# A change to a kernel

A Trainium2 kernel in Tile. Each change is traced through the code before it is run; then its result is given, and at the end why.

## The inputs

From the reference program:

~~~python
kernel_name = 'mk_gnn_resnorm_d2_gnn_r16_d9120f'
def setup_inputs(seed: int=0):
    np.random.seed(seed)
    _w = jnp.asarray
    def _rec_inputs():
        import jax
        import jax.numpy as jnp
        _gk = jax.random.key(seed)
        x = -0.0003713 + 1 * jax.random.normal(jax.random.fold_in(_gk, 1), (6250, 256), jnp.float32)
        src = jax.random.randint(jax.random.fold_in(_gk, 2), (100000,), 0, 6250, jnp.int32)
        dst = jnp.minimum((6250 * jax.random.uniform(jax.random.fold_in(_gk, 3), (100000,)) ** 2.0).astype(jnp.int32), 99999)
        _o = jnp.argsort(dst, stable=True)
        src = src[_o]
        dst = dst[_o]
        edge_type_8 = jax.random.randint(jax.random.fold_in(_gk, 12), (100000,), 0, 8, jnp.int32)
        return (x, src, dst, edge_type_8)
    x, src, dst, edge_type_8 = _rec_inputs()
    def _L0_gnn_setup():
        import jax, jax.numpy as jnp
        import numpy as np
        N, E, D, R, L = (3125, 15625, 256, 8, 3)
        key = jax.random.key(seed)
        k = jax.random.split(key, 7)
        scale = 1.0 / np.sqrt(D)
        x = jax.random.normal(k[0], (N, D), dtype=jnp.float32)
        edge_index = jax.random.randint(k[1], (2, E), 0, N, dtype=jnp.int64)
        edge_type = jax.random.randint(k[2], (E,), 0, R, dtype=jnp.int64)
        W_rel = jax.random.normal(k[3], (L, R, D, D), dtype=jnp.float32) * scale
        W_root = jax.random.normal(k[4], (L, D, D), dtype=jnp.float32) * scale
        bias = jax.random.normal(k[5], (L, D), dtype=jnp.float32) * 0.02
        return {'x': x, 'edge_index': edge_index, 'edge_type': edge_type, 'W_rel': W_rel, 'W_root': W_root, 'bias': bias}
    _L0_gnn_all = _L0_gnn_setup()
    _L0_gnn_in = {k: v for k, v in _L0_gnn_all.items() if k in ('W_rel', 'W_root', 'bias')}
    del _L0_gnn_all
    def _L1_gnn_setup():
        import jax, jax.numpy as jnp
        import numpy as np
        N, IN_CH, HEADS, OUT_CH, E = (3125, 256, 4, 64, 50000)
        key = jax.random.key(seed)
        k1, k2, k3, k4, k5 = jax.random.split(key, 5)
        x = jax.random.normal(k1, (N, IN_CH), dtype=jnp.float32)
        edge_index = jax.random.randint(k2, (2, E), 0, N, dtype=jnp.int64)
        bw = float(np.sqrt(6.0 / (IN_CH + HEADS * OUT_CH)))
        ba = float(np.sqrt(6.0 / (HEADS + OUT_CH)))
        weight = jax.random.uniform(k3, (IN_CH, HEADS * OUT_CH), jnp.float32, -bw, bw)
        attn_l = jax.random.uniform(k4, (HEADS, OUT_CH), jnp.float32, -ba, ba)
        attn_r = jax.random.uniform(k5, (HEADS, OUT_CH), jnp.float32, -ba, ba)
        return {'x': x, 'edge_index': edge_index, 'weight': weight, 'attn_l': attn_l, 'attn_r': attn_r}
    _L1_gnn_all = _L1_gnn_setup()
    _L1_gnn_in = {k: v for k, v in _L1_gnn_all.items() if k in ('weight', 'attn_l', 'attn_r')}
    del _L1_gnn_all
    return {'x': x, 'src': src, 'dst': dst, 'edge_type_8': edge_type_8, 'L0_gnn_W_rel': _L0_gnn_in['W_rel'], 'L0_gnn_W_root': _L0_gnn_in['W_root'], 'L0_gnn_bias': _L0_gnn_in['bias'], 'L1_gnn_weight': _L1_gnn_in['weight'], 'L1_gnn_attn_l': _L1_gnn_in['attn_l'], 'L1_gnn_attn_r': _L1_gnn_in['attn_r']}
~~~

## The kernel

This version passes the check below.

~~~python
import math
from contextlib import ExitStack
import concourse.bass as bass
import concourse.tile as tile
from concourse import bass_isa, mybir
from concourse.bass import ds
from concourse.masks import make_identity
from concourse._compat import with_exitstack
F32 = mybir.dt.float32
I32 = mybir.dt.int32
AF = mybir.ActivationFunctionType
ALU = mybir.AluOpType
AX = mybir.AxisListType
PSUM = bass.MemoryType.PSUM
DRAM = bass.MemoryType.DRAM
DVE = mybir.EngineType.DVE
P = 128
EPS = 1e-5
GT = 4
NS = (4, 3)
PAD = 32
MARGIN = 800
AHEAD = 4
LEAD = 6
GWIN = 256
GK = 8
GCW = 512
class Plan:
    def __init__(self, N, E, R):
        self.N, self.E = N, E
        self.NT = (N + P - 1) // P
        self.T = (E + P - 1) // P
        self.CH = (self.T + P - 1) // P
        self.W = []
        for c in range(self.CH):
            f = min(1.0, (c + 1) * P * P / E)
            step = 2.0 * N * f / E
            self.W.append(min(PAD, math.ceil(P * step + 5 * math.sqrt(P) * step + 2)))
        self.WMAX = max(self.W)
        self.TM = min(range(self.T // 2 - 16, self.T // 2 + 16),
                      key=lambda t: (len(self.shared(t)), abs(t - self.T / 2)))
    def reach(self, tiles):
        return {j for t in tiles for j in range(self.touched(t)[0], self.touched(t)[1] + 1)}
    def shared(self, tm):
        return self.reach(range(tm)) & self.reach(range(tm, self.T))
    def order(self):
        g = [list(range(k, min(k + GT, self.T))) for k in range(0, self.T, GT)][::-1]
        a = [[t for t in k if t >= self.TM] for k in g if k[-1] >= self.TM]
        b = [[t for t in k if t < self.TM] for k in g if k[0] < self.TM]
        n = max(1, len(b) - LEAD)
        seq, k = [], 0
        for i, g in enumerate(b):
            while k < len(a) and k * n <= i * len(a):
                seq.append((0, a[k]))
                k += 1
            seq.append((1, g))
        return seq + [(0, g) for g in a[k:]]
    def high(self, t):
        return max(self.N * ((P * (t + 1) + MARGIN) / self.E) ** 2, 127.0)
    def low(self, t):
        return self.N * (max(0.0, P * t - MARGIN) / self.E) ** 2 - 1.0
    def touched(self, t):
        hi = self.high(t)
        return (max(0, math.floor((self.low(t) - 1) / P)),
                0 if hi == 127.0 else min(self.NT - 1, math.floor((hi + 1) / P)))
@with_exitstack
def kernel_body(
    ctx: ExitStack,
    tc: tile.TileContext,
    x: bass.AP,
    src: bass.AP,
    dst: bass.AP,
    edge_type: bass.AP,
    w_rel: bass.AP,
    w_root: bass.AP,
    bias: bass.AP,
    weight: bass.AP,
    attn_l: bass.AP,
    attn_r: bass.AP,
    out: bass.AP,
):
    nc = tc.nc
    N, D = x.shape
    E = src.shape[0]
    L, R = w_rel.shape[0], w_rel.shape[1]
    H, DH = attn_l.shape
    KC = D // P
    pl = Plan(N, E, R)
    NT, T, CH, WMAX = pl.NT, pl.T, pl.CH, pl.WMAX
    LAST = N - (NT - 1) * P
    assert R * WMAX * KC <= 512 and E >= NT * P and NT <= P
    const = ctx.enter_context(tc.tile_pool(name="const", bufs=1))
    dram = ctx.enter_context(tc.tile_pool(name="dram", bufs=1, space=DRAM))
    xs = [x] + [dram.tile([N, D], F32, name=f"x{l}") for l in range(1, L)]
    flag = const.tile([1, 1], I32, name="flag")
    fast(tc, const, pl, x, xs, src, dst, edge_type, w_rel, w_root, bias, weight,
         attn_l, attn_r, out, flag)
    bad = nc.values_load(flag[0:1, 0:1], min_val=0, max_val=4 * T)
    with tc.If(bad > 0):
        general(tc, x, src, dst, edge_type, w_rel, w_root, bias, weight, attn_l, attn_r, out)
def fast(tc, const, pl, x, xs, src, dst, edge_type, w_rel, w_root, bias, weight,
         attn_l, attn_r, out, flag):
    nc = tc.nc
    N, D = x.shape
    E = src.shape[0]
    L, R = w_rel.shape[0], w_rel.shape[1]
    H, DH = attn_l.shape
    KC = D // P
    NT, T, CH, WMAX = pl.NT, pl.T, pl.CH, pl.WMAX
    KR = KC * R
    with ExitStack() as top:
        tab = top.enter_context(tc.tile_pool(name="tab", bufs=1))
        ident = tab.tile([P, P], F32, name="ident")
        idx = tab.tile([P, CH * P], I32, name="idx")
        key = tab.tile([P, CH * P], F32, name="key")
        pos = tab.tile([1, CH * P], I32, name="pos")
        iota_p = tab.tile([P, 1], F32, name="iota_p")
        eps = tab.tile([P, 1], F32, name="eps")
        bias_b = tab.tile([P, L, D], F32, name="bias_b")
        w1x = tab.tile([P, KC, D + 2 * H], F32, name="w1x")
        altab = tab.tile([P, NT, H], F32, name="altab")
        psi = top.enter_context(tc.tile_pool(name="psi", bufs=1, space=PSUM))
        iota = psi.tile([P, R * WMAX], F32, name="iota")
        dram = top.enter_context(tc.tile_pool(name="lanes", bufs=1, space=DRAM))
        lane = dram.tile([NT * P], I32, name="lane")
        with tc.tile_pool(name="ps_p", bufs=2, space=PSUM) as ps_p:
            tables(tc, pl, ps_p, src, dst, edge_type, ident, idx, key, pos, iota, iota_p,
                   lane, flag, R, H)
        y = dram.tile([NT * P, D], F32, name="y")
        with ExitStack() as s:
            wp = s.enter_context(tc.tile_pool(name="wp", bufs=2))
            sp = s.enter_context(tc.tile_pool(name="sp", bufs=1))
            mp = s.enter_context(tc.tile_pool(name="mp", bufs=8))
            op = s.enter_context(tc.tile_pool(name="op", bufs=AHEAD + 2))
            xp = s.enter_context(tc.tile_pool(name="xp", bufs=3))
            ps_w = s.enter_context(tc.tile_pool(name="ps_w", bufs=5, space=PSUM))
            ps_d = s.enter_context(tc.tile_pool(name="ps_d", bufs=1, space=PSUM))
            ps_t = s.enter_context(tc.tile_pool(name="ps_t", bufs=1, space=PSUM))
            S = [sp.tile([P, KR, n * P + PAD], F32, name=f"S{f}") for f, n in enumerate(NS)]
            hold = {j: sp.tile([P, KR, P], F32, name=f"hold{j}") for j in sorted(pl.shared(pl.TM))}
            nc.vector.memset(eps, EPS)
            for t in S:
                nc.scalar.memzero(t)
            nc.sync.dma_start(bias_b, bias.rearrange("l d -> (l d)").partition_broadcast(P))
            fold_weights(tc, xp, w1x, weight, attn_l, attn_r)
            def load_w(l):
                wr = wp.tile([P, KC, R, D], F32, name="wr")
                wo = wp.tile([P, KC, D], F32, name="wo")
                for k in range(KC):
                    nc.scalar.dma_start(
                        wr[:, k], w_rel[l, :, k * P:(k + 1) * P, :].rearrange("r p e -> p r e"))
                    nc.scalar.dma_start(wo[:, k], w_root[l, k * P:(k + 1) * P, :])
                return wr, wo
            groups = pl.order()
            ready = {}
            for i, (f, g) in enumerate(groups):
                for j in pl.reach(g):
                    ready[f, j] = i
            with tc.manual_schedule():
                nxt = load_w(0)
                for l in range(L):
                    wr, wo = nxt
                    if l + 1 < L:
                        nxt = load_w(l + 1)
                    layer(tc, pl, l, l == L - 1, groups, ready, S, hold, idx, key, pos, iota, ident,
                          wr, wo, bias_b, x, xs, eps, w1x, altab, y,
                          mp, op, xp, ps_w, ps_d, ps_t, H)
        attention(tc, pl, lane, dst, idx, iota_p, ident, eps, w1x, altab, y, out, H)
def tables(tc, pl, ps_t, src, dst, edge_type, ident, idx, key, pos, iota, iota_p, lane, flag,
           R, H):
    nc = tc.nc
    E, NT, T, CH, WMAX = pl.E, pl.NT, pl.T, pl.CH, pl.WMAX
    TF = E // P
    with tc.tile_pool(name="prep", bufs=1) as prep:
        make_identity(nc, ident)
        row = prep.tile([P, R * WMAX], F32, name="row")
        nc.gpsimd.iota(row, pattern=[[1, R * WMAX]], base=0, channel_multiplier=0,
                       allow_small_or_imprecise_dtypes=True)
        nc.gpsimd.iota(iota_p, pattern=[[0, 1]], base=0, channel_multiplier=1,
                       allow_small_or_imprecise_dtypes=True)
        tn = prep.tile([P, CH], F32, name="tn")
        nc.gpsimd.iota(tn, pattern=[[P, CH]], base=0, channel_multiplier=1,
                       allow_small_or_imprecise_dtypes=True)
        nc.scalar.copy(iota, row)
        raw, flt = [], []
        for i, (a, eng) in enumerate(((src, nc.sync), (dst, nc.scalar), (edge_type, nc.sync))):
            r = prep.tile([P, CH, P], I32, name=f"raw{i}")
            nc.vector.memset(r[:, CH - 1], 0)
            n = TF - (CH - 1) * P
            if n:
                eng.dma_start(r[:n, CH - 1],
                              a[(CH - 1) * P * P:TF * P].rearrange("(p k) -> p k", k=P))
            if TF < T:
                eng.dma_start(r[n:n + 1, CH - 1], a[E - P:E].unsqueeze(0))
            if CH > 1:
                for c0, c1 in ((CH - 2, CH - 1), (0, CH - 2)):
                    if c1 > c0:
                        eng.dma_start(r[:, c0:c1], a[c0 * P * P:c1 * P * P].rearrange(
                            "(c p k) -> p c k", p=P, k=P))
            raw.append(r)
            flt.append(prep.tile([P, CH, P], F32, name=f"flt{i}"))
        sf, df, tf = flt
        parts = [(max(0, CH - 2), CH)]
        while parts[-1][0]:
            parts.append((max(0, parts[-1][0] - 4), parts[-1][0]))
        def turned(o, f, c0, c1):
            pt = ps_t.tile([P, 4 * P], F32, name="pt")
            for c in range(c0, c1):
                nc.tensor.transpose(pt[:, (c - c0) * P:(c - c0 + 1) * P], f[:, c], ident)
            nc.vector.tensor_copy(o[:, c0 * P:c1 * P], pt[:, :(c1 - c0) * P])
        for c0, c1 in parts:
            nc.vector.tensor_copy(sf[:, c0:c1], raw[0][:, c0:c1])
            turned(idx, sf, c0, c1)
        wm = prep.tile([P, CH], F32, name="wm")
        for c in range(CH):
            nc.vector.memset(wm[:, c:c + 1], float(pl.W[c] - 1))
        lim = float(pl.N) / float(E) ** 2
        most = prep.tile([P, CH], F32, name="most")
        nc.vector.tensor_scalar(most, tn, float(P), float(P + MARGIN), op0=ALU.mult, op1=ALU.add)
        nc.vector.tensor_tensor(most, most, most, ALU.mult)
        nc.vector.tensor_scalar(most, most, lim, float(P - 1), op0=ALU.mult, op1=ALU.max)
        nc.vector.tensor_tensor(most, most, wm, ALU.subtract)
        least = prep.tile([P, CH], F32, name="least")
        nc.vector.tensor_scalar(least, tn, float(P), float(-MARGIN), op0=ALU.mult, op1=ALU.add)
        nc.vector.tensor_scalar(least, least, 0.0, None, op0=ALU.max)
        nc.vector.tensor_tensor(least, least, least, ALU.mult)
        nc.vector.tensor_scalar(least, least, lim, -1.0, op0=ALU.mult, op1=ALU.add)
        nc.vector.tensor_scalar(least, least, 0.0, None, op0=ALU.max)
        lo = prep.tile([P, CH], F32, name="lo")
        hi = prep.tile([P, CH], F32, name="hi")
        posf = prep.tile([P, CH], F32, name="posf")
        qt = prep.tile([P, CH], F32, name="qt")
        at = prep.tile([P, CH], F32, name="at")
        def remainder(o, c0, c1, n):
            nc.vector.tensor_copy(o, at[:, c0:c1])
            for k in range(1, (NT - 1) // n + 1):
                nc.vector.tensor_scalar(qt[:, c0:c1], at[:, c0:c1], float(k * n * P),
                                        float(-n * P), op0=ALU.is_ge, op1=ALU.mult)
                nc.vector.tensor_tensor(o, o, qt[:, c0:c1], ALU.add)
        def place(o, c0, c1):
            m0, m1 = pl.TM // P, (pl.TM + P - 1) // P
            if min(c1, m1) > c0:
                remainder(o[:, c0:min(c1, m1)], c0, min(c1, m1), NS[1])
            if c1 > max(c0, m1):
                remainder(o[:, max(c0, m1):c1], max(c0, m1), c1, NS[0])
            if m0 < m1 and c0 <= m0 < c1:
                up = prep.tile([P, 1], F32, name="up")
                m = prep.tile([P, 1], F32, name="m")
                remainder(up, m0, m1, NS[0])
                nc.vector.tensor_scalar(m, tn[:, m0:m1], float(pl.TM) - 0.5, None, op0=ALU.is_gt)
                nc.vector.tensor_tensor(up, up, o[:, m0:m1], ALU.subtract)
                nc.vector.scalar_tensor_tensor(o[:, m0:m1], up, m, o[:, m0:m1],
                                               op0=ALU.mult, op1=ALU.add)
        for c0, c1 in parts:
            nc.vector.tensor_copy(df[:, c0:c1], raw[1][:, c0:c1])
            nc.scalar.copy(tf[:, c0:c1], raw[2][:, c0:c1])
            nc.vector.tensor_reduce(lo[:, c0:c1], df[:, c0:c1], AX.X, ALU.min)
            nc.vector.tensor_tensor(
                sf[:, c0:c1], df[:, c0:c1],
                lo[:, c0:c1].unsqueeze(2).to_broadcast([P, c1 - c0, P]), ALU.subtract)
            for c in range(c0, c1):
                nc.vector.scalar_tensor_tensor(sf[:, c], tf[:, c], float(pl.W[c]), sf[:, c],
                                               op0=ALU.mult, op1=ALU.add)
            turned(key, sf, c0, c1)
            nc.vector.tensor_tensor(at[:, c0:c1], lo[:, c0:c1], least[:, c0:c1], ALU.max)
            nc.vector.tensor_tensor(at[:, c0:c1], at[:, c0:c1], most[:, c0:c1], ALU.min)
            place(posf, c0, c1)
            pr = ps_t.tile([P, 4 * P], F32, name="pt")
            for c in range(c0, c1):
                nc.tensor.matmul(pr[0:1, (c - c0) * P:(c - c0 + 1) * P], posf[:, c:c + 1], ident,
                                 start=True, stop=True)
            nc.vector.tensor_copy(pos[0:1, c0 * P:c1 * P], pr[0:1, :(c1 - c0) * P])
        if TF < T:
            nc.vector.memset(key[:P - (E - TF * P), T - 1:T], -1.0)
        lane_i = prep.tile([P, P], I32, name="lane_i")
        nc.vector.tensor_scalar(lane_i, raw[0][:, 0], P - 1, None, op0=ALU.bitwise_and)
        nc.sync.dma_start(lane.rearrange("(t k) -> t k", k=P), lane_i[:NT])
        nc.vector.tensor_reduce(hi, df, AX.X, ALU.max)
        a = prep.tile([P, CH], F32, name="a")
        b = prep.tile([P, CH], F32, name="b")
        bad = prep.tile([P, CH], F32, name="bad")
        nc.vector.tensor_tensor(a, hi, lo, ALU.subtract)
        nc.vector.tensor_tensor(bad, a, wm, ALU.is_gt)
        nc.vector.tensor_tensor(a, lo, most, ALU.is_gt)
        nc.vector.tensor_tensor(bad, bad, a, ALU.add)
        nc.vector.tensor_tensor(a, least, lo, ALU.is_gt)
        nc.vector.tensor_tensor(bad, bad, a, ALU.add)
        nc.vector.tensor_scalar(a, hi, float(P) - 0.5, None, op0=ALU.is_gt)
        nc.vector.tensor_scalar(b, tn, float(NT) - 0.5, None, op0=ALU.is_lt)
        nc.vector.tensor_tensor(a, a, b, ALU.mult)
        nc.vector.tensor_tensor(bad, bad, a, ALU.add)
        nc.vector.tensor_scalar(b, tn, float(T) - 0.5, None, op0=ALU.is_lt)
        nc.vector.tensor_tensor(bad, bad, b, ALU.mult)
        tot = prep.tile([P, 1], F32, name="tot")
        one = prep.tile([P, P], F32, name="one")
        nc.vector.memset(one, 1.0)
        nc.vector.tensor_reduce(tot, bad, AX.X, ALU.add)
        pf = ps_t.tile([P, 4 * P], F32, name="pt")
        nc.tensor.matmul(pf[:, 0:1], one, tot, start=True, stop=True)
        nc.vector.tensor_copy(flag, pf[0:1, 0:1])
def fold_weights(tc, xp, w1x, weight, attn_l, attn_r):
    nc = tc.nc
    D = weight.shape[0]
    H, DH = attn_l.shape
    KC = D // P
    nc.sync.dma_start(w1x[:, :, :D], weight.rearrange("(k p) e -> p k e", p=P))
    with tc.tile_pool(name="fold", bufs=1) as fp:
        for i, a in enumerate((attn_r, attn_l)):
            ab = fp.tile([P, D], F32, name="ab")
            pr = fp.tile([P, KC, D], F32, name="pr")
            nc.sync.dma_start(ab, a.rearrange("h d -> (h d)").partition_broadcast(P))
            nc.vector.tensor_tensor(pr, w1x[:, :, :D], ab.unsqueeze(1).to_broadcast([P, KC, D]),
                                    ALU.mult)
            for k in range(KC):
                nc.vector.tensor_reduce(w1x[:, k, D + i * H:D + (i + 1) * H],
                                        pr[:, k].rearrange("p (h d) -> p h d", h=H), AX.X, ALU.add)
def layer(tc, pl, l, final, groups, ready, S, hold, idx, key, pos, iota, ident, wr, wo, bias_b, x, xs,
          eps, w1x, altab, y, mp, op, xp, ps_w, ps_d, ps_t, H):
    nc = tc.nc
    N, D = x.shape
    KC = D // P
    R = wr.shape[2]
    NT = pl.NT
    LAST = N - (NT - 1) * P
    NG = len(groups)
    table = xs[l]
    done = ([], [])
    late = {j for f, j in ready if f == 0}
    def rows(j):
        return P if j < NT - 1 else LAST
    def onehot(i):
        g = groups[i][1]
        w = R * pl.W[g[0] // P]
        oh = op.tile([P, GT, R * pl.WMAX], F32, name="oh")
        nc.vector.tensor_tensor(
            oh[:, :len(g), :w], iota[:, :w].unsqueeze(1).to_broadcast([P, len(g), w]),
            key[:, g[0]:g[-1] + 1].unsqueeze(2).to_broadcast([P, len(g), w]), ALU.is_equal)
        return oh
    def places(i):
        f, g = groups[i]
        _, v = nc.values_load_multi_w_load_instructions(
            pos[0:1, g[0]:g[-1] + 1], engines=[DVE], min_val=0, max_val=NS[f] * P - 1,
            skip_runtime_bounds_check_because="a remainder of the ring's size")
        return v
    def gather(i):
        g = groups[i][1]
        msg = mp.tile([P, GT, D], F32, name="msg")
        for q, t in enumerate(g):
            nc.gpsimd.indirect_dma_start(
                out=msg[:, q, :], out_offset=None, in_=table,
                in_offset=bass.IndirectOffsetOnAxis(ap=idx[:, t:t + 1], axis=0))
        return msg
    def windows(i, msg, oh):
        g = groups[i][1]
        w = R * pl.W[g[0] // P]
        nb = 512 // (KC * w)
        nb = 4 if nb >= 4 else 2 if nb >= 2 else 1
        res = []
        for n, (q, t) in enumerate(reversed(list(enumerate(g)))):
            if n % nb == 0:
                pb = ps_w.tile([P, 512], F32, name="pw")
            pw = pb[:, (n % nb) * KC * w:(n % nb + 1) * KC * w]
            for k in range(KC):
                nc.tensor.matmul(pw[:, k * w:(k + 1) * w], msg[:, q, k * P:(k + 1) * P],
                                 oh[:, q, :w], start=True, stop=True)
            res.append((q, t, pw))
        return res
    def add(i, wins, vals):
        f, g = groups[i]
        n = NS[f]
        W = pl.W[g[0] // P]
        for q, t, pw in wins:
            a, b = pl.touched(t)
            o = S[f][:, :, ds(vals[q], W)]
            ins = nc.vector.tensor_tensor(
                o, o, pw.rearrange("p (a b) -> p a b", b=W), ALU.add)
            for j in done[f][-n:]:
                assert j > b
                if all((j - m) % n for m in range(a, b + 1)):
                    tc.declare_no_dep(ins.ins, group=f"used{l}_{f}_{j}",
                                      reason="the window lies in other node tiles of the ring")
            for h, j in ready:
                assert (h != f or j <= b or j in done[f]
                        or j % n not in [m % n for m in range(a, b + 1)])
    def load_rows(j):
        n = rows(j)
        t = xp.tile([P, D], F32, name="xin", bufs=4)
        if n < P:
            nc.vector.memset(t, 0.0)
        nc.sync.dma_start(t[:n], table[j * P:j * P + n, :])
        return t
    def turn(t):
        pt = ps_t.tile([P, 4 * P], F32, name="pt")
        for k in range(KC):
            nc.tensor.transpose(pt[:, k * P:(k + 1) * P], t[:, k * P:(k + 1) * P], ident)
        xT = xp.tile([P, KC, P], F32, name="xT", bufs=4)
        nc.scalar.copy(xT.rearrange("p k n -> p (k n)"), pt[:, :D])
        return xT
    def fold(f, j):
        n = NS[f]
        if j % n == 0 and j:
            nc.vector.tensor_tensor(S[f][:, :, :PAD], S[f][:, :, :PAD], S[f][:, :, n * P:],
                                    ALU.add)
            nc.vector.memset(S[f][:, :, n * P:], 0.0)
    def cols(f, j):
        at = (j % NS[f]) * P
        return S[f][:, :, at:at + P]
    def keep(j):
        i = nc.scalar.copy(hold[j], cols(1, j))
        tc.add_to_no_dep_group(f"used{l}_1_{j}", i.ins)
        done[1].append(j)
        clear(1, j)
    def dense(f, j, xT):
        pd = ps_d.tile([P, 512], F32, name="pd")
        s = cols(f, j)
        for k in range(KC):
            nc.tensor.matmul(pd[:, :D], xT[:, k], wo[:, k], start=(k == 0), stop=False)
        for k in range(KC):
            for r in range(R):
                i = nc.tensor.matmul(pd[:, :D], s[:, k * R + r], wr[:, k, r],
                                     start=False, stop=(k == KC - 1 and r == R - 1))
                tc.add_to_no_dep_group(f"used{l}_{f}_{j}", i.ins)
        done[f].append(j)
        return pd
    def clear(f, j):
        i = nc.scalar.memzero(cols(f, j))
        tc.add_to_no_dep_group(f"used{l}_{f}_{j}", i.ins)
    def finish(j, pd):
        n = rows(j)
        nc.vector.tensor_tensor(pd[:, :D], pd[:, :D], bias_b[:, l], ALU.add)
        if not final:
            h = xp.tile([P, D], F32, name="h")
            nc.scalar.activation(h, pd[:, :D], AF.Relu)
            nc.sync.dma_start(xs[l + 1][j * P:j * P + n, :], h[:n])
            return
        xin = xp.tile([P, D], F32, name="xres")
        if n < P:
            nc.vector.memset(xin, 0.0)
        nc.sync.dma_start(xin[:n], x[j * P:j * P + n, :])
        z = xp.tile([P, D], F32, name="z")
        nc.vector.scalar_tensor_tensor(z, pd[:, :D], 0.0, xin, op0=ALU.max, op1=ALU.add)
        st = xp.tile([P, 6], F32, name="st")
        mv = xp.tile([P, 2], F32, name="mv")
        rs = xp.tile([P, 1], F32, name="rs")
        nc.vector.bn_stats(st, z)
        nc.vector.bn_aggr(mv, st)
        nc.scalar.activation(rs, mv[:, 1:2], AF.Sqrt, bias=eps)
        nc.vector.reciprocal(rs, rs)
        yt = xp.tile([P, D], F32, name="yt")
        nc.vector.tensor_scalar(yt, z, mv[:, 0:1], rs, op0=ALU.subtract, op1=ALU.mult)
        nc.sync.dma_start(y[j * P:(j + 1) * P, :], yt)
        return yt
    def logits(j, yt):
        yT = turn(yt)
        pt = ps_t.tile([P, 4 * P], F32, name="pt")
        for k in range(KC):
            nc.tensor.matmul(pt[:, :H], yT[:, k], w1x[:, k, D + H:D + 2 * H],
                             start=(k == 0), stop=(k == KC - 1))
        nc.vector.tensor_copy(altab[:, j], pt[:, :H])
    last = {}
    for (f, j), i in ready.items():
        if f == 0 or j not in late:
            last[j] = (i, f)
    fetch = {}
    for j, (i, f) in last.items():
        fetch.setdefault(max(0, i - 5), []).append(j)
    early = {}
    for j, (i, f) in last.items():
        early.setdefault(max(0, i - 2), []).append(j)
    held, turned, xTs = {}, [], {}
    ohs = [onehot(i) for i in range(min(AHEAD, NG))]
    fin, log = [], []
    for i in range(NG + 5):
        for j in sorted(fetch.get(i, []), reverse=True):
            held[j] = load_rows(j)
        if i < NG:
            msg = gather(i)
            vals = places(i)
        if i + AHEAD < NG:
            ohs.append(onehot(i + AHEAD))
        for j, yt in [t for k, t in log if k <= i - 2]:
            logits(j, yt)
        log = [(k, t) for k, t in log if k > i - 2]
        for f, j, pd in fin:
            yt = finish(j, pd)
            clear(f, j)
            if final:
                log.append((i, (j, yt)))
        fin = []
        if i < NG:
            wins = windows(i, msg, ohs.pop(0))
        for f, j, xT in turned[:1]:
            fin.append((f, j, dense(f, j, xT)))
        turned = turned[1:]
        if i < NG:
            add(i, wins, vals)
        for j in sorted(early.get(i, []), reverse=True):
            xTs[j] = turn(held.pop(j))
        for f, j in sorted((k for k, r in ready.items() if r == i), key=lambda k: -k[1]):
            fold(f, j)
            if f == 1 and j in late:
                keep(j)
                continue
            if j in hold:
                nc.vector.tensor_tensor(cols(f, j), cols(f, j), hold[j], ALU.add)
            turned.append((f, j, xTs.pop(j)))
    assert not (turned or fin or log or held or xTs)
def layernorm(nc, pool, o, z, n, eps, tag):
    st = pool.tile([P, n, 6], F32, name=f"st_{tag}")
    mv = pool.tile([P, n, 2], F32, name=f"mv_{tag}")
    rs = pool.tile([P, n], F32, name=f"rs_{tag}")
    for t in range(n):
        nc.vector.bn_stats(st[:, t], z[:, t])
        nc.vector.bn_aggr(mv[:, t], st[:, t])
    nc.scalar.activation(rs, mv[:, :, 1], AF.Sqrt, bias=eps)
    nc.vector.reciprocal(rs, rs)
    for t in range(n):
        nc.vector.tensor_scalar(o[:, t], z[:, t], mv[:, t, 0:1], rs[:, t:t + 1],
                                op0=ALU.subtract, op1=ALU.mult)
def store(nc, out, o, j0, g):
    N = out.shape[0]
    NT = (N + P - 1) // P
    last = N - (NT - 1) * P
    full = g if j0 + g < NT or last == P else g - 1
    if full:
        nc.sync.dma_start(
            out[j0 * P:(j0 + full) * P, :].rearrange("(t p) d -> p t d", p=P), o[:, :full])
    if full < g:
        nc.sync.dma_start(out[(j0 + full) * P:N, :], o[:last, full])
def softmax(nc, a, s, m, g, H):
    nc.vector.scalar_tensor_tensor(a, s, 0.01, s, op0=ALU.mult, op1=ALU.max)
    nc.vector.tensor_reduce(m, a, AX.X, ALU.max)
    nc.vector.tensor_tensor(a, a, m.unsqueeze(2).to_broadcast([P, g, H]), ALU.subtract)
    nc.scalar.activation(a, a, AF.Exp)
    nc.vector.tensor_reduce(m, a, AX.X, ALU.add)
    nc.vector.reciprocal(m, m)
    nc.vector.tensor_tensor(a, a, m.unsqueeze(2).to_broadcast([P, g, H]), ALU.mult)
def attention(tc, pl, lane, dst, idx, iota_p, ident, eps, w1x, altab, y, out, H):
    nc = tc.nc
    NT = pl.NT
    D = y.shape[1]
    KC = D // P
    DH = D // H
    TW = D + H
    G = 7
    with ExitStack() as s:
        q1 = s.enter_context(tc.tile_pool(name="q1", bufs=1))
        q2 = s.enter_context(tc.tile_pool(name="q2", bufs=2))
        ps_1 = s.enter_context(tc.tile_pool(name="ps_1", bufs=3, space=PSUM))
        ps_2 = s.enter_context(tc.tile_pool(name="ps_2", bufs=3, space=PSUM))
        hi_i = q1.tile([P, NT], I32, name="hi_i")
        hi_f = q1.tile([P, NT], F32, name="hi_f")
        row = q1.tile([P, NT], F32, name="row")
        mask = q1.tile([P, NT, NT], F32, name="mask")
        nc.vector.tensor_scalar(hi_i, idx[:, :NT], 7, None, op0=ALU.arith_shift_right)
        nc.vector.tensor_copy(hi_f, hi_i)
        nc.gpsimd.iota(row, pattern=[[1, NT]], base=0, channel_multiplier=0,
                       allow_small_or_imprecise_dtypes=True)
        nc.vector.tensor_tensor(mask, row.unsqueeze(1).to_broadcast([P, NT, NT]),
                                hi_f.unsqueeze(2).to_broadcast([P, NT, NT]), ALU.is_equal)
        y0 = q1.tile([P, D], F32, name="y0")
        nc.sync.dma_start(y0, y[:P, :])
        py = ps_1.tile([P, 512], F32, name="p1")
        for k in range(KC):
            nc.tensor.transpose(py[:, k * P:(k + 1) * P], y0[:, k * P:(k + 1) * P], ident)
        yT = q1.tile([P, KC, P], F32, name="yT")
        nc.scalar.copy(yT.rearrange("p k n -> p (k n)"), py[:, :D])
        px = ps_1.tile([P, 512], F32, name="p1")
        for k in range(KC):
            nc.tensor.matmul(px[:, :TW], yT[:, k], w1x[:, k, :TW],
                             start=(k == 0), stop=(k == KC - 1))
        xt = q1.tile([P, TW], F32, name="xt")
        nc.scalar.copy(xt, px[:, :TW])
        for j0 in range(0, NT, G):
            g = min(G, NT - j0)
            yg = q2.tile([P, G, D], F32, name="yg")
            nc.sync.dma_start(
                yg[:, :g], y[j0 * P:(j0 + g) * P, :].rearrange("(t p) d -> p t d", p=P))
            oh = []
            for i, a in enumerate((lane, dst)):
                ib = q2.tile([P, G * P], I32, name=f"ib{i}")
                nc.sync.dma_start(ib[:, :g * P], a[j0 * P:(j0 + g) * P].partition_broadcast(P))
                o = q2.tile([P, G * P], F32, name=f"oh{i}")
                nc.vector.tensor_scalar(o[:, :g * P], ib[:, :g * P], iota_p, None,
                                        op0=ALU.is_equal)
                oh.append(o)
            gx = q2.tile([P, G, TW], F32, name="gx")
            ga = q2.tile([P, G, H], F32, name="ga")
            for t in range(g):
                pa = ps_1.tile([P, 512], F32, name="p1")
                nc.tensor.matmul(pa[:, :NT * H], oh[0][:, t * P:(t + 1) * P],
                                 altab.rearrange("p a h -> p (a h)"), start=True, stop=True)
                pb = ps_2.tile([P, 512], F32, name="p2")
                nc.tensor.matmul(pb[:, :TW], oh[1][:, t * P:(t + 1) * P], xt,
                                 start=True, stop=True)
                nc.scalar.copy(gx[:, t], pb[:, :TW])
                sel = q2.tile([P, NT, H], F32, name="sel")
                nc.vector.tensor_tensor(
                    sel, pa[:, :NT * H].rearrange("p (a h) -> p a h", h=H),
                    mask[:, j0 + t].unsqueeze(2).to_broadcast([P, NT, H]), ALU.mult)
                nc.vector.tensor_reduce(ga[:, t], sel.rearrange("p a h -> p h a"), AX.X, ALU.add)
            sc = q2.tile([P, G, H], F32, name="sc")
            a = q2.tile([P, G, H], F32, name="a")
            m = q2.tile([P, G], F32, name="m")
            nc.vector.tensor_tensor(sc[:, :g], ga[:, :g], gx[:, :g, D:], ALU.add)
            softmax(nc, a[:, :g], sc[:, :g], m[:, :g], g, H)
            pd = q2.tile([P, G, H, DH], F32, name="pd")
            td = q2.tile([P, G, DH], F32, name="td")
            nc.vector.tensor_tensor(
                pd[:, :g], gx[:, :g, :D].rearrange("p g (h d) -> p g h d", h=H),
                a[:, :g].unsqueeze(3).to_broadcast([P, g, H, DH]), ALU.mult)
            nc.vector.tensor_reduce(td[:, :g], pd[:, :g].rearrange("p g h d -> p g d h"),
                                    AX.X, ALU.add)
            nc.gpsimd.tensor_tensor(
                pd[:, :g], yg[:, :g].rearrange("p g (h d) -> p g h d", h=H),
                td[:, :g].unsqueeze(2).to_broadcast([P, g, H, DH]), ALU.add)
            z = pd.rearrange("p g h d -> p g (h d)")
            st = q2.tile([P, G, 6], F32, name="st")
            mv = q2.tile([P, G, 2], F32, name="mv")
            rs = q2.tile([P, G], F32, name="rs")
            nb = q2.tile([P, G], F32, name="nb")
            for t in range(g):
                nc.vector.bn_stats(st[:, t], z[:, t])
                nc.vector.bn_aggr(mv[:, t], st[:, t])
            nc.scalar.activation(rs[:, :g], mv[:, :g, 1], AF.Sqrt, bias=eps)
            nc.vector.reciprocal(rs[:, :g], rs[:, :g])
            nc.vector.scalar_tensor_tensor(nb[:, :g], mv[:, :g, 0], -1.0, rs[:, :g],
                                           op0=ALU.mult, op1=ALU.mult)
            o = q2.tile([P, G, D], F32, name="o")
            for t in range(g):
                nc.scalar.activation(o[:, t], z[:, t], AF.Identity, bias=nb[:, t:t + 1],
                                     scale=rs[:, t:t + 1])
            store(nc, out, o, j0, g)
def general(tc, x, src, dst, edge_type, w_rel, w_root, bias, weight, attn_l, attn_r, out):
    nc = tc.nc
    N, D = x.shape
    E = src.shape[0]
    L, R = w_rel.shape[0], w_rel.shape[1]
    H, DH = attn_l.shape
    KC = D // P
    NT = (N + P - 1) // P
    NP = NT * P
    EB = P * GK
    NB = (E + EB - 1) // EB
    NFB = E // EB
    TP = (E - NFB * EB) // GK
    assert TP * GK == E - NFB * EB
    LAST = N - (NT - 1) * P
    AW = NP + GWIN
    TW = D + H
    CW = GCW
    with ExitStack() as ctx:
        const = ctx.enter_context(tc.tile_pool(name="gconst", bufs=1))
        dram = ctx.enter_context(tc.tile_pool(name="gdram", bufs=1, space=DRAM))
        ident = const.tile([P, P], F32, name="gident")
        make_identity(nc, ident)
        iota = const.tile([P, GWIN], F32, name="giota")
        nc.gpsimd.iota(iota, pattern=[[1, GWIN]], base=0, channel_multiplier=0,
                       allow_small_or_imprecise_dtypes=True)
        eps = const.tile([P, 1], F32, name="geps")
        nc.vector.memset(eps, EPS)
        bias_sb = const.tile([P, L, KC], F32, name="gbias")
        with nc.allow_non_contiguous_dma("768 biases"):
            nc.scalar.dma_start(bias_sb, bias.rearrange("l (k p) -> p l k", p=P))
        xr = dram.tile([N * R, D], F32, name="xr")
        tab = dram.tile([N, TW], F32, name="gtab")
        tab_l = dram.tile([N, H], F32, name="gtab_l")
        agg_pool = ctx.enter_context(tc.tile_pool(name="aggp", bufs=1))
        agg = agg_pool.tile([P, KC, AW], F32, name="agg")
        nc.vector.memset(agg[:, :, NP:], 0.0)
        def load_x(t, c0, nt):
            full = nt if c0 + nt < NT or LAST == P else nt - 1
            if full < nt:
                nc.vector.memset(t[:, full, :], 0.0)
                nc.sync.dma_start(t[:LAST, full, :], x[(c0 + full) * P:N, :])
            if full:
                nc.sync.dma_start(
                    t[:, :full, :],
                    x[c0 * P:(c0 + full) * P, :].rearrange("(t p) d -> p t d", p=P))
        with ExitStack() as s:
            idxp = s.enter_context(tc.tile_pool(name="gidxp", bufs=1))
            wp = s.enter_context(tc.tile_pool(name="gw", bufs=1))
            p2 = s.enter_context(tc.tile_pool(name="gp2", bufs=2))
            ps_t = s.enter_context(tc.tile_pool(name="gps_t", bufs=2, space=PSUM))
            ps_m = s.enter_context(tc.tile_pool(name="gps_m", bufs=3, space=PSUM))
            ps_w = s.enter_context(tc.tile_pool(name="gps_w", bufs=2, space=PSUM))
            idx = idxp.tile([P, NB, GK], I32, name="gidx_t")
            rel = idxp.tile([P, NB, GK], F32, name="grel")
            lo_i = idxp.tile([P, NB], I32, name="glo_i")
            more_i = idxp.tile([P, NB], I32, name="gmore_i")
            def load_edges(t, a, fill):
                nc.vector.memset(t[:, NB - 1:, :], fill)
                nc.scalar.dma_start(
                    t[:, :NFB, :], a[:NFB * EB].rearrange("(b p k) -> p b k", p=P, k=GK))
                if TP:
                    nc.scalar.dma_start(
                        t[:TP, NFB, :], a[NFB * EB:].rearrange("(p k) -> p k", k=GK))
            with tc.tile_pool(name="gprep", bufs=1) as prep:
                ty = prep.tile([P, NB, GK], I32, name="gty")
                dsti = prep.tile([P, NB, GK], I32, name="gdsti")
                load_edges(idx, src, 0)
                load_edges(ty, edge_type, 0)
                load_edges(dsti, dst, -1)
                nc.vector.tensor_scalar(idx, idx, float(R), None, op0=ALU.mult)
                nc.vector.tensor_tensor(idx, idx, ty, ALU.add)
                nc.vector.tensor_copy(rel, dsti)
                mm = prep.tile([P, 2, NB], F32, name="gmm")
                mx = prep.tile([P, 2, NB], F32, name="gmx")
                tmp = prep.tile([P, NB, GK], F32, name="gtmp")
                nc.vector.tensor_scalar(tmp, rel, 0.0, 1.0e6, op0=ALU.is_lt, op1=ALU.mult)
                nc.vector.tensor_tensor(tmp, tmp, rel, ALU.add)
                nc.vector.tensor_scalar(tmp, tmp, -1.0, None, op0=ALU.mult)
                nc.vector.tensor_reduce(mm[:, 0], tmp, AX.X, ALU.max)
                nc.vector.tensor_reduce(mm[:, 1], rel, AX.X, ALU.max)
                nc.gpsimd.partition_all_reduce(
                    mx.rearrange("p a b -> p (a b)"), mm.rearrange("p a b -> p (a b)"),
                    P, bass_isa.ReduceOp.max)
                nc.vector.tensor_scalar(mx[:, 0], mx[:, 0], -1.0, None, op0=ALU.mult)
                nc.vector.tensor_scalar(mx, mx, 0.0, float(NP - 1), op0=ALU.max, op1=ALU.min)
                nc.vector.tensor_tensor(
                    rel, rel, mx[:, 0].unsqueeze(2).to_broadcast([P, NB, GK]), ALU.subtract)
                nc.vector.tensor_copy(lo_i, mx[:, 0])
                nc.vector.tensor_tensor(mm[:, 0], mx[:, 1], mx[:, 0], ALU.subtract)
                nc.vector.tensor_scalar(mm[:, 0], mm[:, 0], 0.0, None, op0=ALU.max)
                nc.vector.tensor_copy(more_i, mm[:, 0])
                nc.vector.tensor_scalar(more_i, more_i, GWIN.bit_length() - 1, None,
                                        op0=ALU.arith_shift_right)
            def dense(l, wr, wo):
                for c in range((NP + CW - 1) // CW):
                    n0 = c * CW
                    cw = min(CW, NP - n0)
                    nt = cw // P
                    xT = p2.tile([P, KC, CW], F32, name="gxT")
                    if l == 0:
                        xin = p2.tile([P, CW // P, D], F32, name="gxin")
                        load_x(xin, n0 // P, nt)
                        for t in range(nt):
                            pt = ps_t.tile([P, KC, P], F32, name="gpt")
                            for k in range(KC):
                                nc.tensor.transpose(pt[:, k], xin[:, t, k * P:(k + 1) * P], ident)
                            nc.vector.tensor_copy(xT[:, :, t * P:(t + 1) * P], pt)
                    else:
                        for k in range(KC):
                            nc.scalar.activation(xT[:, k, :cw], agg[:, k, n0:n0 + cw], AF.Relu,
                                                 bias=bias_sb[:, l - 1, k:k + 1])
                    for o in range(KC):
                        pr = ps_m.tile([P, CW], F32, name="gpm")
                        for k in range(KC):
                            nc.tensor.matmul(pr[:, :cw], wo[:, k, o * P:(o + 1) * P],
                                             xT[:, k, :cw], start=(k == 0), stop=(k == KC - 1))
                        nc.vector.tensor_copy(agg[:, o, n0:n0 + cw], pr[:, :cw])
                    for t in range(nt):
                        j = n0 // P + t
                        rows = P if j < NT - 1 else LAST
                        st = p2.tile([P, R, D], F32, name="gst")
                        for q in range(R // 2):
                            pm = ps_m.tile([P, CW], F32, name="gpm")
                            for k in range(KC):
                                nc.tensor.matmul(pm, xT[:, k, t * P:(t + 1) * P],
                                                 wr[:, k, 2 * q:2 * q + 2, :],
                                                 start=(k == 0), stop=(k == KC - 1))
                            nc.vector.tensor_copy(
                                st[:, 2 * q:2 * q + 2, :].rearrange("p r d -> p (r d)"), pm)
                        nc.sync.dma_start(
                            xr[j * P * R:(j * P + rows) * R, :].rearrange("(n r) d -> n r d", r=R),
                            st[:rows])
            def edges():
                with tc.For_i(0, NB) as b:
                    more = nc.values_load(more_i[0:1, ds(b, 1)], min_val=0, max_val=NP // GWIN)
                    lo = nc.values_load(lo_i[0:1, ds(b, 1)], engines=[DVE],
                                        min_val=0, max_val=NP - 1)
                    ib = p2.tile([P, GK], I32, name="gib")
                    rb = p2.tile([P, GK], F32, name="grb")
                    nc.vector.tensor_copy(ib, idx[:, ds(b, 1), :].rearrange("p b k -> p (b k)"))
                    nc.vector.tensor_copy(rb, rel[:, ds(b, 1), :].rearrange("p b k -> p (b k)"))
                    msg = p2.tile([P, GK, D], F32, name="gmsg")
                    for k in range(GK):
                        nc.gpsimd.indirect_dma_start(
                            out=msg[:, k, :], out_offset=None, in_=xr,
                            in_offset=bass.IndirectOffsetOnAxis(ap=ib[:, k:k + 1], axis=0))
                    with tc.For_i(0, more + 1) as i:
                        at = nc.s_assert_within(lo + i * GWIN, 0, NP - 1)
                        oh = p2.tile([P, GK, GWIN], F32, name="goh")
                        nc.vector.tensor_tensor(
                            oh, iota.unsqueeze(1).to_broadcast([P, GK, GWIN]),
                            rb.unsqueeze(2).to_broadcast([P, GK, GWIN]), ALU.is_equal)
                        pw = ps_w.tile([P, KC, GWIN], F32, name="gpw")
                        for o in range(KC):
                            for k in range(GK):
                                nc.tensor.matmul(pw[:, o], msg[:, k, o * P:(o + 1) * P], oh[:, k],
                                                 start=(k == 0), stop=(k == GK - 1))
                        nc.vector.tensor_tensor(agg[:, :, ds(at, GWIN)], agg[:, :, ds(at, GWIN)],
                                                pw, ALU.add)
                        nc.vector.tensor_scalar(rb, rb, float(-GWIN), None, op0=ALU.add)
            for l in range(L):
                wr = wp.tile([P, KC, R, D], F32, name="gwr")
                wo = wp.tile([P, KC, D], F32, name="gwo")
                for k in range(KC):
                    nc.sync.dma_start(
                        wr[:, k], w_rel[l, :, k * P:(k + 1) * P, :].rearrange("r p e -> p r e"))
                    nc.sync.dma_start(wo[:, k], w_root[l, k * P:(k + 1) * P, :])
                dense(l, wr, wo)
                edges()
        hold = ctx.enter_context(tc.tile_pool(name="ghold", bufs=1))
        q1 = ctx.enter_context(tc.tile_pool(name="gq1", bufs=1))
        q2 = ctx.enter_context(tc.tile_pool(name="gq2", bufs=2))
        ps_a = ctx.enter_context(tc.tile_pool(name="gps_a", bufs=2, space=PSUM))
        w_sb = hold.tile([P, KC, D], F32, name="gw_sb")
        nc.sync.dma_start(w_sb, weight.rearrange("(k p) e -> p k e", p=P))
        attn = hold.tile([P, 2, D], F32, name="gattn")
        for i, a in enumerate((attn_l, attn_r)):
            nc.sync.dma_start(attn[:, i], a.rearrange("h d -> (h d)").partition_broadcast(P))
        y = hold.tile([P, NT, D], F32, name="gy")
        gidx = hold.tile([P, 2, NT], I32, name="ggidx")
        for i, a in enumerate((src, dst)):
            ei = q1.tile([NT, P], I32, name="gei")
            ef = q1.tile([NT, P], F32, name="gef")
            nc.vector.memset(ei, 0)
            if NT > 1:
                nc.sync.dma_start(ei[:NT - 1], a[:(NT - 1) * P].rearrange("(t p) -> t p", p=P))
            nc.sync.dma_start(ei[NT - 1:NT, :LAST], a[(NT - 1) * P:N].unsqueeze(0))
            nc.vector.tensor_copy(ef, ei)
            pe = ps_a.tile([P, NT], F32, name="gpe")
            nc.tensor.transpose(pe, ef, ident[:NT, :NT])
            nc.vector.tensor_copy(gidx[:, i], pe)
        for j in range(NT):
            rows = P if j < NT - 1 else LAST
            xin = q2.tile([P, 1, D], F32, name="gxin2")
            load_x(xin, j, 1)
            hT = q2.tile([P, KC, P], F32, name="ghT")
            for k in range(KC):
                nc.scalar.activation(hT[:, k], agg[:, k, j * P:(j + 1) * P], AF.Relu,
                                     bias=bias_sb[:, L - 1, k:k + 1])
            z = q2.tile([P, 1, D], F32, name="gz")
            ph = ps_a.tile([P, KC, P], F32, name="gph")
            for k in range(KC):
                nc.tensor.transpose(ph[:, k], hT[:, k], ident)
            nc.vector.tensor_tensor(z[:, 0], xin[:, 0], ph.rearrange("p k d -> p (k d)"), ALU.add)
            layernorm(nc, q2, y[:, j:j + 1], z, 1, eps, "ga")
            py = ps_a.tile([P, KC, P], F32, name="gph")
            for k in range(KC):
                nc.tensor.transpose(py[:, k], y[:, j, k * P:(k + 1) * P], ident)
            yT = q2.tile([P, KC, P], F32, name="gyT")
            nc.scalar.copy(yT, py)
            px = ps_a.tile([P, D], F32, name="gpx")
            for k in range(KC):
                nc.tensor.matmul(px, yT[:, k], w_sb[:, k], start=(k == 0), stop=(k == KC - 1))
            tb = q2.tile([P, TW], F32, name="gtb")
            nc.scalar.copy(tb[:, :D], px)
            pr = q2.tile([P, 2, D], F32, name="gpr")
            al = q2.tile([P, H], F32, name="gal")
            nc.vector.tensor_tensor(pr, tb[:, :D].unsqueeze(1).to_broadcast([P, 2, D]), attn,
                                    ALU.mult)
            nc.vector.tensor_reduce(al, pr[:, 0].rearrange("p (h d) -> p h d", h=H), AX.X, ALU.add)
            nc.vector.tensor_reduce(tb[:, D:], pr[:, 1].rearrange("p (h d) -> p h d", h=H),
                                    AX.X, ALU.add)
            nc.sync.dma_start(tab[j * P:j * P + rows, :], tb[:rows])
            nc.sync.dma_start(tab_l[j * P:j * P + rows, :], al[:rows])
        for j in range(NT):
            gx = q2.tile([P, 1, TW], F32, name="ggx")
            ga = q2.tile([P, 1, H], F32, name="gga")
            nc.gpsimd.indirect_dma_start(
                out=gx[:, 0, :], out_offset=None, in_=tab,
                in_offset=bass.IndirectOffsetOnAxis(ap=gidx[:, 1, j:j + 1], axis=0))
            nc.gpsimd.indirect_dma_start(
                out=ga[:, 0, :], out_offset=None, in_=tab_l,
                in_offset=bass.IndirectOffsetOnAxis(ap=gidx[:, 0, j:j + 1], axis=0))
            sc = q2.tile([P, 1, H], F32, name="gs")
            a = q2.tile([P, 1, H], F32, name="ga_")
            m = q2.tile([P, 1], F32, name="gm")
            nc.vector.tensor_tensor(sc, ga, gx[:, :, D:], ALU.add)
            softmax(nc, a, sc, m, 1, H)
            pd = q2.tile([P, 1, H, DH], F32, name="gpd")
            td = q2.tile([P, 1, DH], F32, name="gtd")
            nc.vector.tensor_tensor(
                pd, gx[:, :, :D].rearrange("p g (h d) -> p g h d", h=H),
                a.unsqueeze(3).to_broadcast([P, 1, H, DH]), ALU.mult)
            nc.vector.tensor_reduce(td, pd.rearrange("p g h d -> p g d h"), AX.X, ALU.add)
            nc.vector.tensor_tensor(
                pd, y[:, j:j + 1].rearrange("p g (h d) -> p g h d", h=H),
                td.unsqueeze(2).to_broadcast([P, 1, H, DH]), ALU.add)
            o = q2.tile([P, 1, D], F32, name="go")
            layernorm(nc, q2, o, pd.rearrange("p g h d -> p g (h d)"), 1, eps, "gb")
            store(nc, out, o, j, 1)
_INS = ["x", "src", "dst", "edge_type_8", "L0_gnn_W_rel", "L0_gnn_W_root", "L0_gnn_bias",
        "L1_gnn_weight", "L1_gnn_attn_l", "L1_gnn_attn_r"]
def kernel(**inputs):
    import numpy as _np
    import concourse.bacc as _bacc
    from concourse.bass_utils import run_bass_kernel_spmd as _run
    nc = _bacc.Bacc("TRN2", target_bir_lowering=False, num_devices=1)
    arrays, args = {}, []
    for name in _INS:
        a = _np.ascontiguousarray(inputs[name])
        arrays[f"in_{name}_dram"] = a
        args.append(nc.dram_tensor(f"in_{name}_dram", a.shape, mybir.dt.from_np(a.dtype),
                                   kind="ExternalInput").ap())
    shape = inputs["x"].shape
    args.append(nc.dram_tensor("out_0_dram", shape, F32, kind="ExternalOutput").ap())
    with tile.TileContext(nc) as tc:
        kernel_body(tc, *args)
    r = _run(nc, [arrays], core_ids=[0])
    return r.results[0]["out_0_dram"]
~~~

## The check

Each version is built for the chip and then run in the instruction-level simulator with its race detector on. The run must end, and the outputs must be finite and agree with the reference within bounds. A version can fail by a data race, a semaphore race, a deadlock, NaN or inf, wrong values, a read of memory that it has not written, or a refusal by the build. The simulator fills memory that was never written with NaN and refuses most reads of bytes that still belong to an earlier tile. Tile gives a tile its slot at its first write; tiles of one tag take their slots in the order in which the code first writes them, while other ready work may be reordered; a deadlock over slots is found when the kernel is built. The race detector takes semaphore waits and drains, with what follows from them, as order. Queue order serves between TensorE's matmuls and transposes, except in the row-tile case below; on another engine it does not order a compute instruction's write after an earlier compute instruction's read, whatever the distance. It also counts as data races, when nothing orders them, two engines on one PSUM bank and 32-partition quadrant, reads included; two matmuls from different row tiles of one tiling mode into one bank and quadrant; and two Pool instructions in which different Q7 cores both read or both write the same 16 partitions, the cores being counted from each operand's start partition. A wait on an engine's compute instruction covers its earlier compute instructions. Most reads of SBUF or PSUM bytes last written under another tensor's name are refused, padding included.

## Change 1, to the kernel above

~~~diff
--- before.py
+++ after.py
@@ -20,6 +20,7 @@
 NS = (4, 3)
 PAD = 32
 MARGIN = 800
+PIECE = 6
 AHEAD = 4
 LEAD = 6
 GWIN = 256
@@ -415,13 +416,17 @@
         s = cols(f, j)
         for k in range(KC):
             nc.tensor.matmul(pd[:, :D], xT[:, k], wo[:, k], start=(k == 0), stop=False)
+            yield
         for k in range(KC):
             for r in range(R):
                 i = nc.tensor.matmul(pd[:, :D], s[:, k * R + r], wr[:, k, r],
                                      start=False, stop=(k == KC - 1 and r == R - 1))
                 tc.add_to_no_dep_group(f"used{l}_{f}_{j}", i.ins)
+                if k < KC - 1 or r < R - 1:
+                    yield
         done[f].append(j)
-        return pd
+        fin.append((f, j, pd))
+        yield
     def clear(f, j):
         i = nc.scalar.memzero(cols(f, j))
         tc.add_to_no_dep_group(f"used{l}_{f}_{j}", i.ins)
@@ -486,12 +491,15 @@
             clear(f, j)
             if final:
                 log.append((i, (j, yt)))
-        fin = []
+        fin.clear()
         if i < NG:
             wins = windows(i, msg, ohs.pop(0))
-        for f, j, xT in turned[:1]:
-            fin.append((f, j, dense(f, j, xT)))
-        turned = turned[1:]
+        n = PIECE * max(1, len(turned)) if i < NG else KC * (R + 1)
+        while turned and n > 0:
+            if next(turned[0], False) is False:
+                turned.pop(0)
+                break
+            n -= 1
         if i < NG:
             add(i, wins, vals)
         for j in sorted(early.get(i, []), reverse=True):
@@ -503,7 +511,7 @@
                 continue
             if j in hold:
                 nc.vector.tensor_tensor(cols(f, j), cols(f, j), hold[j], ALU.add)
-            turned.append((f, j, xTs.pop(j)))
+            turned.append(dense(f, j, xTs.pop(j)))
     assert not (turned or fin or log or held or xTs)
 def layernorm(nc, pool, o, z, n, eps, tag):
     st = pool.tile([P, n, 6], F32, name=f"st_{tag}")
~~~

### Trace

1. Hunks in order.
 - `PIECE = 6`: a new constant, a number of matmuls per trip.
 - `dense` becomes a generator. It touches `pd` (tag `pd`, `ps_d` bufs=1, one bank), `xT` (bufs=4), the `S[f]` columns, `done[f]` and `fin`.
 - `fin.clear()` replaces `fin = []`. The `while turned and n > 0` loop replaces one whole `dense` per trip.
 - `turned.append(dense(f, j, xTs.pop(j)))`: the queue now holds generators.

2. Python mechanics. Does `fin` inside `dense` reach the loop's list? `fin, log = [], []` runs before the first `next`, and `fin.clear()` keeps the same list, so the closure sees it. `yield` returns None, which is not False, so `next(turned[0], False) is False` means exhaustion only. The arguments are bound at creation. `n` in `layer` shadows nothing, since the helpers set their own `n`.

3. Yields per tile: KC=2 and R=8 give 2 + 15 + 1 = 18. Alone in the queue a tile gets 6, 6, 6. `fin` is appended in the third trip with n at 0, and the spent generator is popped in the fourth trip, whose `break` does no work. With two queued, n=12 per trip.

4. Does a second tile open `pd` before the first is drained? After a completion the loop either has n=0 or meets False and breaks. The next generator's first matmul is therefore traced at the earliest one trip later, after `finish(j, pd)`. One bank suffices. The group's `start=(k == 0)` clears only that bank's bits, and the windows and transposes between the pieces write `ps_w` and `ps_t` banks. The Trainium skill (PSUM) limits the clear to the bank and quadrants written, so the partial sum survives.

5. The real danger is the ring. A node tile must be multiplied and cleared before a window reaches its alias (j-4 for f=0, j-3 for f=1). The `add` assert accepts `j in done[f]`, one trip before `clear`, so both a build refusal and lost sums are possible. Real numbers are needed.
 N=6250, E=100000, T=782. TM: shared is {12} alone at 394, nearest to 391. So a = groups 195..98 (98), b = groups 98..0 (99), NG=197, n=93. The first 19 pairs alternate (a_k at 2k, b_k at 2k+1), an extra a enters at i=19, and afterwards a_k sits at 2k-1.

6. Ready trip and alias trip for f=0, from `touched`:
 - 48: lowest tile 768, a3, trip 6; tile 44 first reached at 756, a6, trip 12.
 - 47: 760, a5, trip 10; alias 748, a8, trip 16.
 - 46: 751, a8, trip 16; alias 739, a11, trip 22.
 - 45: 20, alias 26. 44: 24, alias 30. 43: 28, alias 34. 42: 32, alias 38. 41: 36, alias 43.
 - 40: 39, alias 47. 39: 45, alias 51. 38: 49, alias 57. 37: 53, alias 61. 36: 57, alias 65. 35: 63, alias 71.
 For f=1: 11 ready at 15, 10 at 25, 9 at 33, 8 at 44, 7 at 54, 6 at 66. Tile 12 goes through `keep` and never queues on ring 1.

7. The queue by hand.
 - 48: trips 7, 8, 9; `fin` 9, clear 10 (limit 12). 47: 11 to 13, clear 14 (limit 16).
 - 11: 6 in trip 16, 12 in trip 17 (two queued), spent. Trip 18 only pops. 46: 19, 20, then in 21 the rest (45 has joined). `fin` 21, clear at the head of 22, limit 22. In trip 22 `clear` is traced before `add`, so the alias is met with zeroed columns, with no trip to spare.
 - 45: 22 to 24, clear 25 (26). 44: 26, 27, clear 28 (30). 10: 28, 29. 43: 31, 32, 33, clear 34, limit 34: again just in time.
 - 42: 34, 35, clear 36 (38). 9: 36, 37. 41: 39, 40, clear 41 (43). 40: 42 to 44, clear 45 (47). 8: 46, 47.
 - 39: 48, 49, 50, clear 51, limit 51: just in time a third time.
 - 38: clear 54 (57). 37: 55, 56, clear 57 (61). 7: 57, 58. 36: 60 to 62, clear 63 (65). 35: 64 to 66, clear 67 (71).
 Lower tiles have more edges, so the gap grows: tile 16 has about 30 edge tiles between ready and alias. Ring 1 is wide: tile 10 is ready at 25, its alias is reached at tile 322, b18, trip 37, and it is cleared at 30. No assert fires and no window lands between `fin` and `clear`.

8. Ordering of `add` against unfinished pieces. While j is not in `done`, `add` declares no exemption, so a DVE add waits for the pieces already issued and later pieces wait for that add. PE traces windows, then the piece, then the DVE add, so every wait points backward and no cycle forms. Once j is done, exemption needs `all((j - m) % n ...)`, meaning disjoint ring columns. In trips 22, 34 and 51 the alias fails that test for the clear just traced, so the add waits for the ACT `clear`.

9. Slots of `xT` (bufs=4). `turn` runs two trips before ready, and the slot lives until the second piece, the last matmul that reads `xT`. At trip 23: 44, 10. At 26: 44, 10, 43. At 31: 43, 42, 9. At 52: 37, 7. At 55: 37, 7, 36. The final layer adds one short-lived tile from `logits`: trip 27 (tile 45) and trip 32 (tile 10) reach three, as do 53 and 56. These fit the four slots when freed slots are taken from a free pool, which is how Tile allots them. A strict rotation would give the `logits` tile at 27 the slot of 44, last read in trip 26; no printed line shows such a rotation.

10. Tail. Tile 12 on ring 0 is ready at 190 after 13 at 188. 13 ends by 191, the pop falls at 192, 12 runs 193 to 195, and 196 pops. Tile 0 is ready at 196. Trip 197 has n=18 and finishes it, 198 pops and finishes, `logits` runs at 200, and the range ends at 201. The closing assert holds.

11. Weighing. Operands, shapes and sizes are unchanged. The riskiest access is the window add on the alias of 46, 43 and 39, closed by `clear(f, j)` standing above `add(i, wins, vals)` in the same trip. Second is the use of `xT`'s four slots. The forecast is a pass, with a small residue for a slot refusal or a miscounted ring trip.

Verdict before the run: it passes the check (chance of passing: 86 in 100).

### Result

The version passed the check.

## Why change 1 passed

A near version deadlocked:

~~~text
DeadlockException: Deadlock detected!
Tile msg_22868 (needed by I-22871, InstDMACopy from kernel.py::350) is waiting for a slot of tag 'msg' (without tag= or offset=, a tile's tag is its name) of pool 'mp' (bufs=8); all of that tag's slots are held by msg_22450, msg_22521, msg_22565, msg_22637, msg_22675, msg_22726, msg_22773, msg_22824.
Tile pd_22439 (needed by I-22440, InstMatmult from kernel.py::418) is waiting for a slot of tag 'pd' (without tag= or offset=, a tile's tag is its name) of pool 'ps_d' (bufs=1); all of that tag's slots are held by pd_22380.
If the tiles on a line above must be live at the same time, raise bufs= for their tag or give some of them another tag.
[cut]
~~~

From that version to this one:

~~~diff
--- before.py
+++ after.py
@@ -499,6 +499,6 @@
             if next(turned[0], False) is False:
                 turned.pop(0)
-            else:
-                n -= 1
+                break
+            n -= 1
         if i < NG:
             add(i, wins, vals)
~~~

The place most easily broken is the single bank of tag `pd`: `ps_d` has `bufs=1`. The slot is released only after `finish(j, pd)` has read the tile, and that is traced at the head of the next trip. A next tile that opened `pd` in the trip that fills `fin` would therefore wait for that read, and under `manual_schedule` all that stands behind its first matmul on TensorE would wait too; that deadlocks if the read itself waits for any of it.

The lines that prevent it are `turned.pop(0)` followed by `break`. A generator yields 18 times. If `fin.append((f, j, pd))` uses the last of `n`, the loop ends; if budget remains, the next call returns False and `break` ends the loop. Either way `finish` is traced before the next first matmul. In trip 21, for example, two tiles are queued, so `n` is 12; tile 46 takes 6, and the break discards the other 6.

Without the break, leftover budget starts the next tile at once. The near version's message shows this: `pd_22439` waits for the slot held by `pd_22380`. That matmul then stands on TensorE ahead of later work, such as `turn`, whose ScalarE copy likely precedes the read in `finish`. The message does not print that path. The full `msg` tag is likely a consequence, since gathers wait on windows behind the blocked matmul. The rule on slots comes from the message and the tile's release after its last access.

On a chip. No chip run of this version is shown, and a pass in the simulator leaves that open.

The trace in hindsight. The forecast was right. Step 4 decided it, with step 3's count of 18.

Step 5, "afterwards a_k sits at 2k-1", is false past k=39: further extras enter at i=38, 56 and 75, so a40 sits at 78 and a97 at 190. The trips used in step 7 stay below that.

Step 10, "the pop falls at 192, 12 runs 193 to 195, and 196 pops", is false: tile 12 joins at 190, so trip 191 has `n` = 12 and pops tile 13 itself; tile 12 runs 192 to 194 and 195 pops. The ending at 200 stands.

Step 9 rested on a guess about slot allotment; the pass settles that the build finds no slot deadlock over `xT`.

To carry over. When a whole accumulation is split into budgeted pieces, check that leftover budget cannot open the next tile of a `bufs=1` tag before the line that drains the previous one is traced.
